# A change to a kernel

A Trainium2 kernel in Tile for eight cores. Each change is traced through the code before it is run; then its result is given, and at the end why.

## The inputs

From the reference program:

~~~python
kernel_name = 'mk_adaln_d1_jaxref_r8_658952'
_drawn_inputs = setup_float32
def setup_float32(seed: int=0):
    np.random.seed(seed)
    _w = jnp.asarray
    def _L0_attn_setup():
        import jax, jax.numpy as jnp
        import numpy as np
        D = 128
        key = jax.random.key(0)
        k0, k1, k2, k3 = jax.random.split(key, 4)
        x = jax.random.normal(k0, (4, 256, D), dtype=jnp.float32)
        Wk = jax.random.normal(k1, (D, D), dtype=jnp.float32) * 0.02
        Wq = jax.random.normal(k2, (D, D), dtype=jnp.float32) * 0.02
        Wv = jax.random.normal(k3, (D, D), dtype=jnp.float32) * 0.02
        return {'x': x, 'Wk': Wk, 'Wq': Wq, 'Wv': Wv}
    _L0_attn_in = _L0_attn_setup()
    def _L0_ffn_setup():
        import jax, jax.numpy as jnp
        import numpy as np
        B, S, H, E, K = (2, 128, 128, 8, 2)
        F = 4 * H
        key = jax.random.key(0)
        ks = jax.random.split(key, 8)
        std = 0.02
        return {'x': jax.random.normal(ks[0], (B, S, H), jnp.float32), 'gate_w': jax.random.normal(ks[1], (E, H), jnp.float32) * (std / np.sqrt(H)), 'gate_bias': jnp.zeros((E,), jnp.float32), 'Wu': jax.random.normal(ks[2], (E, F, H), jnp.float32) * std, 'bu': jnp.zeros((E, F), jnp.float32), 'Wd': jax.random.normal(ks[3], (E, H, F), jnp.float32) * std, 'bd': jnp.zeros((E, H), jnp.float32), 'sWu': jax.random.normal(ks[4], (F, H), jnp.float32) * std, 'sbu': jnp.zeros((F,), jnp.float32), 'sWd': jax.random.normal(ks[5], (H, F), jnp.float32) * std, 'sbd': jnp.zeros((H,), jnp.float32)}
    _L0_ffn_in = _L0_ffn_setup()
    _L0_c = _w((lambda *s: np.random.randn(*s).astype(np.float32) * 0.05)(2, 128))
    _L0_wmod = _w((lambda *s: np.random.randn(*s).astype(np.float32) * 0.05)(128, 6 * 128) * 128 ** (-0.5))
    _d = {'L0_attn_x': _L0_attn_in['x'], 'L0_attn_Wk': _L0_attn_in['Wk'], 'L0_attn_Wq': _L0_attn_in['Wq'], 'L0_attn_Wv': _L0_attn_in['Wv'], 'L0_ffn_gate_w': _L0_ffn_in['gate_w'], 'L0_ffn_gate_bias': _L0_ffn_in['gate_bias'], 'L0_ffn_Wu': _L0_ffn_in['Wu'], 'L0_ffn_bu': _L0_ffn_in['bu'], 'L0_ffn_Wd': _L0_ffn_in['Wd'], 'L0_ffn_bd': _L0_ffn_in['bd'], 'L0_ffn_sWu': _L0_ffn_in['sWu'], 'L0_ffn_sbu': _L0_ffn_in['sbu'], 'L0_ffn_sWd': _L0_ffn_in['sWd'], 'L0_ffn_sbd': _L0_ffn_in['sbd'], 'L0_c': _L0_c, 'L0_wmod': _L0_wmod}
    _x0 = _d['L0_attn_x']
    _d['L0_attn_x'] = jax.random.normal(jax.random.fold_in(jax.random.key(0), 1), (2, 2048, 128), dtype=_x0.dtype)
    del _x0
    return _d
def setup_float32(seed=0):
    import zlib
    import numpy as np
    out = dict(_drawn_inputs(seed))
    spreads = {'L0_ffn_gate_bias': (0.0, 0.352),
     'L0_ffn_bu': (0.0, 0.8),
     'L0_ffn_bd': (0.0, 0.467),
     'L0_ffn_sbu': (0.0, 0.8),
     'L0_ffn_sbd': (0.0, 2.0)}
    factors = {'L0_attn_Wk': 8.0,
     'L0_attn_Wq': 8.0,
     'L0_attn_Wv': 8.0,
     'L0_ffn_gate_w': 5.202,
     'L0_ffn_Wu': 6.016,
     'L0_ffn_Wd': 5.437,
     'L0_ffn_sWu': 8.0,
     'L0_ffn_sWd': 8.0,
     'L0_c': 2.695,
     'L0_wmod': 2.765}
    for name, (base, spread) in spreads.items():
        noise = np.random.default_rng([zlib.crc32(name.encode()), seed]).standard_normal(out[name].shape)
        drawn = base * np.exp(spread * noise) if base else spread * noise
        out[name] = jnp.asarray(drawn.astype(out[name].dtype))
    for name, factor in factors.items():
        out[name] = (out[name] * factor).astype(out[name].dtype)
    return out
def setup_inputs():
    return {k: jnp.asarray(v).astype(jnp.bfloat16) for k, v in setup_float32(0).items()}
~~~

## The kernel

This version passes the check below.

~~~python
import numpy as np
import ml_dtypes
import concourse.bass as bass
from concourse import mybir
from contextlib import ExitStack
BF = mybir.dt.bfloat16
F32 = mybir.dt.float32
I32 = mybir.dt.int32
ALU = mybir.AluOpType
ACTF = mybir.ActivationFunctionType
AX = mybir.AxisListType
NEG = -1e30
def input_shard_spec():
    eight = ("core_a", "core_b", "hbm")
    return {
        "L0_attn_x": ("core_a", None, None),
        "L0_c": ("core_a", None),
        "L0_ffn_Wu": (eight, None, None),
        "L0_ffn_Wd": (eight, None, None),
    }
def _mask_table():
    def tok(i):
        return 256 * (i // 2) + 2 * np.arange(128) + (i % 2)
    t = np.zeros((4, 2, 128, 4, 128), np.float32)
    for j in range(4):
        q = tok(j)
        for i in range(4):
            bad = tok(i)[:, None] > q[None, :]
            t[j, 0, :, i, :] = np.where(bad, NEG, 0.0)
            t[j, 1, :, i, :] = np.where(bad.T, NEG, 0.0)
    return t.reshape(4, 2, 128, 512).astype(ml_dtypes.bfloat16)
def kernel(tc, ins, outs):
    nc = tc.nc
    x = ins["L0_attn_x"][0]
    out = outs[0]
    G8 = [list(range(8))]
    masks = nc.inline_tensor(_mask_table(), name="mask_table")
    with ExitStack() as es:
        cp = es.enter_context(tc.tile_pool(name="cp", bufs=1))
        wp = es.enter_context(tc.tile_pool(name="wp", bufs=3))
        psA = es.enter_context(tc.psum_pool(name="psA", bufs=3))
        psB = es.enter_context(tc.psum_pool(name="psB", bufs=3))
        psO = es.enter_context(tc.psum_pool(name="psO", bufs=2))
        ET = mybir.EngineType
        ALL = {ET.PE, ET.Activation, ET.DVE, ET.Pool, ET.SP}
        manual = ExitStack()
        manual.enter_context(tc.manual_schedule(engines=ALL))
        ident = cp.tile([128, 128], BF, name="ident")
        nc.gpsimd.memset(ident[:], 0.0)
        nc.gpsimd.affine_select(
            out=ident[:], in_=ident[:], compare_op=ALU.not_equal, fill=1.0, base=0,
            pattern=[[-1, 128]], channel_multiplier=1,
        )
        epsT = cp.tile([128, 1], F32, name="epsT")
        nc.gpsimd.memset(epsT[:], 1e-5)
        identP = cp.tile([128, 128], BF, name="identP")
        nc.gpsimd.tensor_scalar(identP[:], ident[:], -1.0 / 128.0, None, ALU.add)
        cT = cp.tile([128, 1], BF, name="cT")
        xg = [cp.tile([128, 4, 128], BF, name=f"xg{g}") for g in range(4)]
        wmod = cp.tile([128, 768], BF, name="wmod")
        wqkv = cp.tile([128, 3, 128], BF, name="wqkv")
        def load_x(eng, g):
            eng.dma_start(
                out=xg[g][:].rearrange("p (b u) d -> p b u d", u=2),
                in_=x[512 * g : 512 * (g + 1), :].rearrange("(b p u) d -> p b u d", p=128, u=2),
            )
        nc.scalar.preload_act_table_set("natural_log_exp_and_others")
        nc.scalar.dma_start(out=cT[:], in_=ins["L0_c"].rearrange("o d -> d o"))
        nc.scalar.dma_start(out=wmod[:], in_=ins["L0_wmod"][:, :])
        nc.scalar.dma_start(out=wqkv[:, 0], in_=ins["L0_attn_Wq"][:, :])
        pid = nc.sync.partition_id()
        jp = pid % 4
        xqb = cp.tile([128, 4, 128], BF, name="xqb")
        nc.sync.dma_start(
            out=xqb[:],
            in_=x[:, :].rearrange("(s b p u) d -> b u p s d", s=4, b=2, u=2)[bass.ds(jp // 2, 1), bass.ds(jp % 2, 1)].rearrange(
                "b u p s d -> (b u p) s d"
            ),
        )
        load_x(nc.sync, 0)
        load_x(nc.sync, 1)
        nc.sync.dma_start(out=wqkv[:, 1], in_=ins["L0_attn_Wk"][:, :])
        mk = cp.tile([128, 512], BF, name="mk")
        nc.sync.dma_start(out=mk[:], in_=masks[bass.ds(jp, 1), 0, :, :].rearrange("o p f -> (o p) f"))
        load_x(nc.sync, 2)
        wun = cp.tile([128, 4, 128], BF, name="wun")
        nc.sync.dma_start(out=wun[:], in_=ins["L0_ffn_Wu"][0].rearrange("(n p) d -> p n d", p=128))
        wdn = cp.tile([128, 512], BF, name="wdn")
        nc.sync.dma_start(out=wdn[:], in_=ins["L0_ffn_Wd"][0])
        load_x(nc.sync, 3)
        swun = cp.tile([128, 4, 128], BF, name="swun")
        nc.sync.dma_start(out=swun[:], in_=ins["L0_ffn_sWu"][:, :].rearrange("(n p) d -> p n d", p=128))
        swdn = cp.tile([128, 512], BF, name="swdn")
        nc.sync.dma_start(out=swdn[:], in_=ins["L0_ffn_sWd"][:, :])
        mkq = cp.tile([128, 512], BF, name="mkq")
        nc.sync.dma_start(out=mkq[:], in_=masks[bass.ds(jp, 1), 1, :, :].rearrange("o p f -> (o p) f"))
        nc.gpsimd.dma_start(out=wqkv[:, 2], in_=ins["L0_attn_Wv"][:, :])
        misc = cp.tile([44, 128], BF, name="misc")
        nc.gpsimd.dma_start(out=misc[0:32, :], in_=ins["L0_ffn_bu"][:, :].rearrange("e (n p) -> (e n) p", p=128))
        nc.gpsimd.dma_start(out=misc[32:36, :], in_=ins["L0_ffn_sbu"][:].rearrange("(n p) -> n p", p=128))
        nc.gpsimd.dma_start(out=misc[36:44, :], in_=ins["L0_ffn_gate_w"][:, :])
        bd9 = cp.tile([9, 128], BF, name="bd9")
        nc.gpsimd.dma_start(out=bd9[0:8, :], in_=ins["L0_ffn_bd"][:, :])
        nc.gpsimd.dma_start(out=bd9[8:9, :], in_=ins["L0_ffn_sbd"][:].unsqueeze(0))
        gbias = cp.tile([128, 8], BF, name="gbias")
        nc.gpsimd.dma_start(out=gbias[:], in_=ins["L0_ffn_gate_bias"][:].unsqueeze(0).to_broadcast([128, 8]))
        ident32 = cp.tile([128, 128], F32, name="ident32")
        nc.gpsimd.tensor_copy(ident32[:], ident[:])
        wt = cp.tile([128, 4, 9], F32, name="wt")
        nc.gpsimd.memset(wt[:, :, 8:9], 0.1)
        def stats(src, pairs, name):
            t = cp.tile([128, pairs, 6], F32, name=f"st_{name}")
            for b in range(pairs):
                nc.vector.bn_stats(t[:, b], src(b).rearrange("p u d -> p d u"))
            return t
        def rstd(t, pairs, name):
            r = cp.tile([128, pairs, 2], F32, name=f"rs_{name}")
            nc.scalar.activation(r[:], t[:, :, 2::3], ACTF.Ln, scale=1.0 / 128.0, bias=epsT[:])
            nc.scalar.activation(r[:], r[:], ACTF.Exp, scale=-0.5)
            return r
        def normalise(eng, dst, src, st, rs, i):
            b, u = divmod(i, 2)
            eng.tensor_scalar(dst, src, st[:, b, 1 + 3 * u : 2 + 3 * u], rs[:, b, u : u + 1], ALU.subtract, ALU.mult)
        wz = cp.tile([128, 512], BF, name="wz")
        nc.vector.memset(wz[:], 0.0)
        pwarm = psA.tile([128, 512], F32, name="pwarm", tag="a")
        def warm(n, w=128):
            for _ in range(n):
                nc.tensor.matmul(pwarm[:, 0:w], lhsT=wz[:, 0:128], rhs=wz[:, 0:w], start=True, stop=True)
        xT = [cp.tile([128, 512], BF, name=f"xT{g}") for g in range(4)]
        V = [cp.tile([128, 4, 129], BF, name=f"V{g}") for g in range(4)]
        for g in range(4):
            nc.vector.memset(V[g][:, :, 128:129], 1.0)
        st = [None] * 4
        rs = [None] * 4
        def kstats(g):
            st[g] = stats(lambda b: xg[g][:, 2 * b : 2 * b + 2, :], 2, f"k{g}")
        def tr4(src):
            pz = psB.tile([128, 512], BF, name="pz", tag="b")
            for i in range(4):
                nc.tensor.transpose(pz[:, i * 128 : (i + 1) * 128], src[:, i], ident[:])
            return pz
        def trw(up, dn):
            pt = psB.tile([128, 1024], BF, name="pt", tag="b")
            for n in range(4):
                nc.tensor.transpose(pt[:, n * 128 : (n + 1) * 128], up[:, n, :], ident[:])
            for n in range(4):
                nc.tensor.transpose(pt[:, 512 + n * 128 : 512 + (n + 1) * 128], dn[:, n * 128 : (n + 1) * 128], ident[:])
            return pt
        ee = cp.tile([128, 3], F32, name="ee")
        warm(7, 512)
        nc.scalar.activation(ee[:, 0:1], cT[:], ACTF.Exp, scale=-1.0)
        nc.vector.tensor_scalar(ee[:, 1:2], ee[:, 0:1], 1.0, None, ALU.add)
        nc.vector.reciprocal(ee[:, 2:3], ee[:, 1:2])
        sc = cp.tile([128, 1], BF, name="sc")
        nc.vector.tensor_tensor(sc[:], ee[:, 2:3], cT[:], ALU.mult)
        sc2 = cp.tile([128, 128], BF, name="sc2")
        nc.vector.tensor_scalar(sc2[:], sc[:].to_broadcast([128, 128]), 2.0, None, ALU.mult)
        pc = psB.tile([128, 8], F32, name="pc", tag="b")
        for n, idx in enumerate((1, 0, 3, 4)):
            nc.tensor.matmul(pc[:, n : n + 1], lhsT=wmod[:, idx * 128 : (idx + 1) * 128], rhs=sc[:], start=True, stop=True)
        mods = cp.tile([128, 4], F32, name="mods")
        nc.vector.tensor_scalar(mods[:, 0:4:3], pc[:, 0:4:3], 1.0, None, ALU.add)
        nc.vector.tensor_copy(mods[:, 1:3], pc[:, 1:3])
        pg = psB.tile([128, 256], F32, name="pg", tag="b")
        nc.tensor.matmul(pg[:, 0:128], lhsT=sc2[:], rhs=wmod[:, 256:384], start=True, stop=True)
        nc.tensor.matmul(pg[:, 128:256], lhsT=sc2[:], rhs=wmod[:, 640:768], start=True, stop=True)
        warm(5)
        TP = cp.tile([128, 128], BF, name="TP")
        nc.vector.tensor_scalar(TP[:], identP[:], mods[:, 0:1], None, ALU.mult)
        sab = cp.tile([128, 128], BF, name="sab")
        nc.gpsimd.tensor_copy(sab[:], mods[:, 1:2].to_broadcast([128, 128]))
        stq = stats(lambda b: xqb[:, 2 * b : 2 * b + 2, :], 2, "q")
        rsq = rstd(stq, 2, "q")
        pw = psB.tile([128, 512], F32, name="pw", tag="b")
        nc.tensor.matmul(pw[:, 0:128], lhsT=wqkv[:, 0], rhs=TP[:], start=True, stop=True)
        nc.tensor.matmul(pw[:, 128:256], lhsT=wqkv[:, 1], rhs=TP[:], start=True, stop=True)
        nc.tensor.matmul(pw[:, 256:257], lhsT=wqkv[:, 0], rhs=sab[:, 0:1], start=True, stop=True)
        AA = cp.tile([128, 257], BF, name="AA")
        nc.scalar.copy(AA[:], pw[:, 0:257])
        gab = cp.tile([128, 256], F32, name="gab")
        gsg = cp.tile([128, 256], F32, name="gsg")
        ga2 = cp.tile([128, 256], F32, name="ga2")
        pgs = cp.tile([128, 256], F32, name="pgs")
        nc.vector.tensor_copy(pgs[:], pg[:])
        nc.vector.scalar_tensor_tensor(ga2[:, 0:128], pgs[:, 0:128], -1.0, pgs[:, 0:128], ALU.mult, ALU.max)
        nc.vector.tensor_scalar(gsg[:, 0:128], pgs[:, 0:128], 0.0, 0.5, ALU.is_ge, ALU.subtract)
        nc.vector.scalar_tensor_tensor(gab[:, 0:128], ga2[:, 0:128], 0.5, gsg[:, 0:128], ALU.max, ALU.mult)
        pM = psB.tile([128, 132], F32, name="pM", tag="b")
        nc.tensor.matmul(pM[:, 0:128], lhsT=AA[:, 0:128], rhs=AA[:, 128:256], start=True, stop=True)
        nc.tensor.matmul(pM[:, 128:129], lhsT=AA[:, 128:256], rhs=AA[:, 256:257], start=True, stop=True)
        M = cp.tile([128, 128], BF, name="M")
        m0 = cp.tile([128, 1], F32, name="m0")
        warm(3)
        pzx0 = tr4(xg[0])
        warm(6)
        zq = cp.tile([128, 4, 128], BF, name="zq")
        for i in range(4):
            r = rsq[:, i // 2, i % 2 : i % 2 + 1]
            if i == 3:
                nc.scalar.mul(zq[:, i], xqb[:, i], r)
            else:
                nc.vector.tensor_scalar(zq[:, i], xqb[:, i], r, None, ALU.mult)
        nc.scalar.mul(M[:], pM[:, 0:128], 1.0 / np.sqrt(128.0))
        nc.scalar.mul(m0[:], pM[:, 128:129], 1.0 / np.sqrt(128.0))
        pwv = psB.tile([128, 256], F32, name="pwv", tag="b")
        nc.tensor.matmul(pwv[:, 0:128], lhsT=TP[:], rhs=wqkv[:, 2], start=True, stop=True)
        nc.tensor.matmul(pwv[:, 128:256], lhsT=sab[:], rhs=wqkv[:, 2], start=True, stop=True)
        pzq = tr4(zq)
        kstats(0)
        zqT = cp.tile([128, 512], BF, name="zqT")
        nc.vector.tensor_copy(zqT[:], pzq[:])
        nc.scalar.copy(xT[0][:], pzx0[:])
        rs[0] = rstd(st[0], 2, "k0")
        WV = cp.tile([128, 128], BF, name="WV")
        nc.vector.tensor_tensor(WV[:], pwv[:, 0:128], gab[:, 0:128], ALU.mult)
        cst = cp.tile([128, 128], F32, name="cst")
        nc.vector.tensor_tensor(cst[:], pwv[:, 128:256], gab[:, 0:128], ALU.mult)
        warm(8)
        pG = psB.tile([128, 512], F32, name="pG", tag="b")
        nc.tensor.matmul(pG[:], lhsT=M[:], rhs=zqT[:], start=True, stop=True)
        G = cp.tile([128, 512], BF, name="G")
        nc.scalar.activation(G[:], pG[:], ACTF.Identity, bias=m0[:])
        xqc = cp.tile([128, 4, 128], F32, name="xqc")
        for s in range(4):
            nc.gpsimd.tensor_tensor(xqc[:, s], xqb[:, s], cst[:], ALU.add)
        nc.gpsimd.tensor_scalar(gsg[:, 128:256], pgs[:, 128:256], 0.0, 0.5, ALU.is_ge, ALU.subtract)
        nc.gpsimd.tensor_tensor(ga2[:, 128:256], pgs[:, 128:256], gsg[:, 128:256], ALU.mult)
        nc.gpsimd.tensor_scalar(ga2[:, 128:256], ga2[:, 128:256], 0.25, 2.0, ALU.max, ALU.mult)
        nc.gpsimd.tensor_tensor(gab[:, 128:256], ga2[:, 128:256], gsg[:, 128:256], ALU.mult)
        def values(g):
            pv_ = psB.tile([128, 4, 128], F32, name="pv_", tag="b")
            for i in range(4):
                nc.tensor.matmul(pv_[:, i], lhsT=xT[g][:, i * 128 : (i + 1) * 128], rhs=WV[:], start=True, stop=True)
            return pv_
        def values_out(g, pv_):
            nc.vector.tensor_tensor(
                V[g][:, :, 0:128], pv_[:], rs[g][:].rearrange("p b u -> p (b u)").unsqueeze(2).to_broadcast([128, 4, 128]), ALU.mult
            )
        poA = psO.tile([128, 2, 129], F32, name="poA", tag="o")
        poB = psO.tile([128, 2, 129], F32, name="poB", tag="o")
        def scores(ps, g, i, W):
            blk = slice(i * 128, (i + 1) * 128)
            nc.tensor.matmul(ps[:, 0:128], lhsT=ident[:], rhs=mk[:, blk], start=True, stop=False)
            nc.tensor.matmul(ps[:, 0:128], lhsT=xT[g][:, blk], rhs=G[:, g * 128 : (g + 1) * 128], start=False, stop=True)
            if W > 128:
                nc.tensor.matmul(ps[:, 128:W], lhsT=xT[g][:, blk], rhs=G[:, (g + 1) * 128 : 512], start=True, stop=True)
        def pv(g, i, pT):
            first, last = (g == 0 and i == 0), i == 3
            for s in range(g, 4):
                po, c = (poA if s < 2 else poB), s % 2
                nc.tensor.matmul(
                    po[:, c], lhsT=pT[:, (s - g) * 128 : (s - g + 1) * 128], rhs=V[g][:, i],
                    start=first and c == 0, stop=(s == g and last and c == 1),
                )
        h2T = cp.tile([128, 512], BF, name="h2T")
        h2T32 = cp.tile([128, 512], F32, name="h2T32")
        x2 = cp.tile([128, 4, 128], F32, name="x2")
        lg = cp.tile([128, 4, 8], F32, name="lg")
        rl = cp.tile([128, 4], F32, name="rl")
        check = []
        sel = cp.tile([128, 4, 8], F32, name="sel")
        bad = cp.tile([128, 4], BF, name="bad")
        def denominators(po, sl):
            good = cp.tile([128, 2], F32, name=f"good{sl.start}")
            nc.vector.tensor_scalar(good[:], po[:, :, 128], 1e-30, None, ALU.is_ge)
            nc.vector.scalar_tensor_tensor(good[:], po[:, :, 128], 1e30, good[:], ALU.is_le, ALU.mult)
            nc.vector.tensor_scalar(bad[:, sl], good[:], -1.0, 1.0, ALU.mult, ALU.add)
        def after(po, h):
            sl = slice(2 * h, 2 * h + 2)
            nc.vector.reciprocal(rl[:, sl], po[:, :, 128])
            check.append(lambda: denominators(po, sl))
            for k in range(2):
                nc.vector.scalar_tensor_tensor(x2[:, 2 * h + k], po[:, k, 0:128], rl[:, 2 * h + k : 2 * h + k + 1], xqc[:, 2 * h + k], ALU.mult, ALU.add)
            st2 = stats(lambda b: x2[:, sl, :], 1, f"x2{h}")
            yield
            rs2 = rstd(st2, 1, f"x2{h}")
            if h == 1:
                dum = cp.tile([128, 2], F32, name="dum")
                nc.scalar.activation(dum[:], rs2[:, 0], ACTF.Gelu)
            yield
            z2 = cp.tile([128, 2, 128], F32, name=f"zz{h}")
            pz2 = [psB.tile([128, 128], F32, name="pz2", tag="b") for k in range(2)]
            for k in range(2):
                normalise(nc.vector, z2[:, k], x2[:, 2 * h + k], st2, rs2, k)
                nc.tensor.transpose(pz2[k][:], z2[:, k], ident32[:])
            for k in range(2):
                c = slice(128 * (2 * h + k), 128 * (2 * h + k + 1))
                nc.vector.tensor_scalar(h2T32[:, c], pz2[k][:], mods[:, 3:4], mods[:, 2:3], ALU.mult, ALU.add)
                (nc.vector.tensor_copy if h == 0 else nc.scalar.copy)(h2T[:, c], h2T32[:, c])
            yield
            pl = psB.tile([128, 2, 8], F32, name="pl", tag="b")
            for k in range(2):
                c = slice(128 * (2 * h + k), 128 * (2 * h + k + 1))
                nc.tensor.matmul(pl[:, k], lhsT=h2T32[:, c], rhs=mT[:, 36:44], start=True, stop=True)
            nc.vector.tensor_tensor(lg[:, sl], pl[:], gbias[:].unsqueeze(1).to_broadcast([128, 2, 8]), ALU.add)
            for k in range(2):
                nc.vector.max(m8[:, 2 * h + k], lg[:, 2 * h + k])
            yield
        m8 = cp.tile([128, 4, 8], F32, name="m8")
        mine = cp.tile([128, 1024], BF, name="mine")
        every = cp.tile([128, 8, 1024], BF, name="every")
        shw = cp.tile([128, 1024], BF, name="shw")
        mT = cp.tile([128, 44], F32, name="mT")
        units = [(g, i) for g in range(4) for i in range(4)]
        pss = {}
        pts = {}
        def unit_scores(n):
            g, i = units[n]
            pss[n] = psA.tile([128, 512], F32, name="ps", tag="a")
            scores(pss[n], g, i, 128 * (4 - g))
        def unit_exp(n):
            g, i = units[n]
            W = 128 * (4 - g)
            pts[n] = wp.tile([128, 512], BF, name="pT", tag="pT", bufs=8)
            nc.scalar.activation(pts[n][:, 0:W], pss[n][:, 0:W], ACTF.Exp, scale=rs[g][:, i // 2, i % 2 : i % 2 + 1])
        def unit_pv(n):
            pv(*units[n], pts[n])
        def unit(n, lag=3):
            if n < 16:
                unit_scores(n)
                unit_exp(n)
            if n >= lag:
                unit_pv(n - lag)
        A = after(poA, 0)
        B = after(poB, 1)
        unit(0)
        kstats(1)
        pz1 = tr4(xg[1])
        nc.vector.tensor_copy(xT[1][:], pz1[:])
        unit(1)
        pv0 = values(0)
        values_out(0, pv0)
        rs[1] = rstd(st[1], 2, "k1")
        unit(2)
        pv1 = values(1)
        kstats(2)
        rs[2] = rstd(st[2], 2, "k2")
        unit(3)
        values_out(1, pv1)
        pz2_ = tr4(xg[2])
        nc.vector.tensor_copy(xT[2][:], pz2_[:])
        unit(4)
        kstats(3)
        rs[3] = rstd(st[3], 2, "k3")
        ptm = trw(wun, wdn)
        nc.vector.tensor_copy(mine[:], ptm[:])
        with tc.collective(replica_groups=G8, shared_outs=[every[:]], sems=1) as cc:
            (recv,) = cc.sems
            inc = cc.remote_dma_broadcast_einops(every[:], mine[:], remote_sem=recv, repeat="R p f -> S p R f")
            cc.wait_inc(recv, inc, acquire=[every[:]])
        unit(5)
        pv2 = values(2)
        values_out(2, pv2)
        unit(6)
        pz3 = tr4(xg[3])
        nc.vector.tensor_copy(xT[3][:], pz3[:])
        unit(7)
        pv3 = values(3)
        values_out(3, pv3)
        unit(8)
        unit(9)
        pm = psB.tile([128, 48], BF, name="pm", tag="b")
        nc.tensor.transpose(pm[:, 0:44], misc[0:44, :], ident[0:44, 0:44])
        nc.vector.tensor_copy(mT[:], pm[:, 0:44])
        unit(10)
        next(A)
        next(A)
        unit(11)
        unit(12)
        pts_ = trw(swun, swdn)
        nc.vector.tensor_copy(shw[:, 0:512], pts_[:, 0:512])
        nc.vector.tensor_scalar(shw[:, 512:1024], pts_[:, 512:1024], 0.1, None, ALU.mult)
        unit(13)
        unit(14)
        unit(15)
        unit(16)
        unit(17)
        next(A)
        unit(18)
        next(B)
        warm(6, 512)
        next(B)
        next(A)
        warm(3, 512)
        next(B)
        a1s = {}
        def up(key, W, bias, c0=0, n=512):
            a1 = wp.tile([128, 4, 512], BF, name="a1", tag="a1")
            for k in range(4):
                pu = psA.tile([128, 512], F32, name="pu", tag="a")
                nc.tensor.matmul(pu[:, 0:n], lhsT=W[:, k * 128 : (k + 1) * 128], rhs=h2T[:, c0 : c0 + n], start=True, stop=True)
                nc.scalar.activation(a1[:, k, 0:n], pu[:, 0:n], ACTF.Gelu, bias=bias[:, k : k + 1])
            a1s[key] = a1
        def down(key, W, slots=4, extra=None):
            a1 = a1s.pop(key)
            py = psO.tile([128, 4, 128], F32, name="py", tag="o")
            for s in range(slots):
                for n in range(4):
                    nc.tensor.matmul(
                        py[:, s], lhsT=a1[:, n, s * 128 : (s + 1) * 128], rhs=W[:, 512 + n * 128 : 512 + (n + 1) * 128],
                        start=(n == 0), stop=(n == 3 and extra is None),
                    )
                if extra is not None:
                    nc.tensor.matmul(py[:, s], lhsT=extra[:, s * 128 : (s + 1) * 128], rhs=bd9[:], start=False, stop=True)
            return py
        acc = cp.tile([128, 4, 128], F32, name="acc")
        th = cp.tile([128, 4, 8], F32, name="th")
        sm = cp.tile([128, 4], F32, name="sm")
        wb = cp.tile([128, 4, 9], BF, name="wb")
        wT = cp.tile([9, 512], BF, name="wT")
        def weights():
            nc.vector.tensor_tensor(sel[:], lg[:], m8[:, :, 1:2].to_broadcast([128, 4, 8]), ALU.is_ge)
            nc.vector.scalar_tensor_tensor(th[:], th[:], 1.0, sel[:], ALU.add, ALU.mult)
            nc.vector.tensor_reduce(sm[:], th[:], AX.X, ALU.add)
            nc.vector.tensor_scalar(sm[:], sm[:], 2e-6, None, ALU.add)
            nc.vector.reciprocal(sm[:], sm[:])
            nc.vector.tensor_tensor(wt[:, :, 0:8], th[:], sm[:].unsqueeze(2).to_broadcast([128, 4, 8]), ALU.mult)
            nc.vector.tensor_copy(wb[:], wt[:])
            pwt = psB.tile([9, 512], BF, name="pwt", tag="b")
            for s in range(4):
                nc.tensor.transpose(pwt[:, s * 128 : (s + 1) * 128], wb[:, s], ident[:])
            nc.vector.tensor_copy(wT[:], pwt[:])
        def accumulate(py, wc):
            for s in range(4):
                nc.vector.scalar_tensor_tensor(acc[:, s], py[:, s], wc[:, s : s + 1], acc[:, s], ALU.mult, ALU.add)
        def W_of(e):
            return shw if e == 8 else every[:, e, :]
        def bias_of(e):
            return mT[:, 4 * e : 4 * e + 4]
        nbad = cp.tile([1, 1], I32, name="nbad")
        onesc = cp.tile([128, 1], BF, name="onesc")
        nc.vector.memset(onesc[:], 1.0)
        up(8, shw, bias_of(8))
        next(B)
        nc.scalar.activation(th[:], lg[:], ACTF.Tanh, scale=0.5)
        up(0, W_of(0), bias_of(0))
        for f in check:
            f()
        weights()
        pn = psB.tile([1, 4], F32, name="pn", tag="b")
        nc.tensor.matmul(pn[:], lhsT=onesc[:], rhs=bad[:], start=True, stop=True)
        nc.vector.tensor_reduce(nbad[:], pn[:], AX.X, ALU.max)
        pysh = down(8, shw, extra=wT)
        nc.vector.tensor_copy(acc[:], pysh[:])
        gbB = cp.tile([128, 128], BF, name="gbB")
        W1 = cp.tile([128, 1024], BF, name="W1")
        wc1 = cp.tile([128, 4], F32, name="wc1")
        for e in range(1, 7):
            up(e, W_of(e), bias_of(e))
            accumulate(down(e - 1, W_of(e - 1)), wt[:, :, e - 1])
            if e == 1:
                nc.vector.tensor_copy(gbB[:], gab[:, 128:256])
                nc.vector.tensor_copy(wc1[:], wt[:, :, 7])
            if e == 2:
                nc.vector.tensor_copy(W1[:, 0:512], every[:, 7, 0:512])
                nc.vector.tensor_tensor(
                    W1[:, 512:1024].rearrange("p (n h) -> p n h", h=128), every[:, 7, 512:1024].rearrange("p (n h) -> p n h", h=128),
                    gbB[:].unsqueeze(1).to_broadcast([128, 4, 128]), ALU.mult,
                )
        b1 = bias_of(7)
        accumulate(down(6, W_of(6)), wt[:, :, 6])
        manual.close()
        def slow():
            sp = cp
            zfT = []
            for g in range(4):
                zf = wp.tile([128, 4, 128], BF, name="zf", tag="zf")
                for i in range(4):
                    normalise(nc.vector, zf[:, i], xg[g][:, i], st[g], rs[g], i)
                pz = tr4(zf)
                t = sp.tile([128, 512], BF, name=f"zfT{g}")
                nc.vector.tensor_copy(t[:], pz[:])
                zfT.append(t)
            one = sp.tile([1, 128], BF, name="one")
            nc.vector.memset(one[:], 1.0)
            for s in range(4):
                Gs = G[:, s * 128 : (s + 1) * 128]
                mx = wp.tile([128, 4], F32, name="mx", tag="mx")
                for g in range(s + 1):
                    ps = psA.tile([128, 512], F32, name="ps", tag="a")
                    nc.tensor.matmul(ps[:], lhsT=Gs, rhs=zfT[g][:], start=True, stop=(g != s))
                    if g == s:
                        nc.tensor.matmul(ps[:], lhsT=ident[:], rhs=mkq[:], start=False, stop=True)
                    nc.vector.reduce_max(mx[:, g : g + 1], ps[:], AX.X)
                negm = wp.tile([128, 1], BF, name="negm", tag="negm")
                nc.vector.tensor_reduce(negm[:], mx[:, 0 : s + 1], AX.X, ALU.max, negate=True)
                pr = psB.tile([1, 128], F32, name="pr", tag="b")
                nc.tensor.matmul(pr[:], lhsT=negm[:], rhs=ident[:], start=True, stop=True)
                nrow = wp.tile([1, 128], BF, name="nrow", tag="nrow")
                nc.vector.tensor_copy(nrow[:], pr[:])
                po = psO.tile([128, 129], F32, name="po", tag="o")
                for g in range(s + 1):
                    for i in range(4):
                        blk = slice(i * 128, (i + 1) * 128)
                        ps = psA.tile([128, 512], F32, name="ps", tag="a")
                        nc.tensor.matmul(ps[:, 0:128], lhsT=zfT[g][:, blk], rhs=Gs, start=True, stop=False)
                        if g == s:
                            nc.tensor.matmul(ps[:, 0:128], lhsT=ident[:], rhs=mk[:, blk], start=False, stop=False)
                        nc.tensor.matmul(ps[:, 0:128], lhsT=one[:], rhs=nrow[:], start=False, stop=True)
                        pT = wp.tile([128, 512], BF, name="pT", tag="pT", bufs=8)
                        nc.scalar.activation(pT[:, 0:128], ps[:, 0:128], ACTF.Exp)
                        nc.tensor.matmul(po[:], lhsT=pT[:, 0:128], rhs=V[g][:, i], start=(g == 0 and i == 0), stop=(g == s and i == 3))
                nc.vector.reciprocal(rl[:, s : s + 1], po[:, 128:129])
                nc.vector.scalar_tensor_tensor(x2[:, s], po[:, 0:128], rl[:, s : s + 1], xqc[:, s], ALU.mult, ALU.add)
            for h in range(2):
                st2 = stats(lambda b: x2[:, 2 * h : 2 * h + 2, :], 1, f"slow{h}")
                rs2 = rstd(st2, 1, f"slow{h}")
                for k in range(2):
                    s = 2 * h + k
                    z2 = wp.tile([128, 128], F32, name="sz2", tag="sz2")
                    normalise(nc.vector, z2[:], x2[:, s], st2, rs2, k)
                    pz = psB.tile([128, 128], F32, name="spz", tag="b")
                    nc.tensor.transpose(pz[:], z2[:], ident32[:])
                    c = slice(s * 128, (s + 1) * 128)
                    nc.vector.tensor_scalar(h2T32[:, c], pz[:], mods[:, 3:4], mods[:, 2:3], ALU.mult, ALU.add)
                    nc.vector.tensor_copy(h2T[:, c], h2T32[:, c])
                    pl = psB.tile([128, 8], F32, name="spl", tag="b")
                    nc.tensor.matmul(pl[:], lhsT=h2T32[:, c], rhs=mT[:, 36:44], start=True, stop=True)
                    nc.vector.tensor_tensor(lg[:, s], pl[:], gbias[:], ALU.add)
                nc.vector.max(m8[:, 2 * h], lg[:, 2 * h])
                nc.vector.max(m8[:, 2 * h + 1], lg[:, 2 * h + 1])
            nc.scalar.activation(th[:], lg[:], ACTF.Tanh, scale=0.5)
            weights()
            for e in [8] + list(range(8)):
                up(e, W_of(e), bias_of(e))
                py = down(e, W_of(e), extra=wT if e == 8 else None)
                if e == 8:
                    nc.vector.tensor_copy(acc[:], py[:])
                else:
                    accumulate(py, wt[:, :, e])
            nc.vector.memset(wc1[:], 0.0)
        nb = nc.values_load(nbad[0:1, 0:1], min_val=0, max_val=512, skip_runtime_bounds_check_because="a count of at most 512 queries")
        with tc.If(nb > 0, preferred_fallthrough_block=False):
            slow()
        manual = ExitStack()
        manual.enter_context(tc.manual_schedule(engines={ET.PE, ET.Activation, ET.DVE}))
        gbc = gab[:, 128:256].unsqueeze(1).to_broadcast([128, 2, 128])
        res = [cp.tile([128, 2, 128], BF, name=f"res{h}") for h in range(2)]
        full = [cp.tile([128, 2, 8, 128], BF, name=f"full{h}") for h in range(2)]
        for h in range(2):
            up(f"half{h}", W1, b1, 256 * h, 256)
            sl = slice(2 * h, 2 * h + 2)
            nc.vector.tensor_tensor(acc[:, sl], acc[:, sl], gbc, ALU.mult)
            nc.vector.tensor_tensor(acc[:, sl], acc[:, sl], x2[:, sl], ALU.add)
        for h in range(2):
            py = down(f"half{h}", W1, 2)
            for k in range(2):
                s = 2 * h + k
                nc.vector.scalar_tensor_tensor(res[h][:, k], py[:, k], wc1[:, s : s + 1], acc[:, s], ALU.mult, ALU.add)
        manual.close()
        with tc.collective(replica_groups=G8, shared_outs=[full[0][:], full[1][:]], sems=2) as cc:
            incs = [
                cc.remote_dma_broadcast_einops(full[h][:], res[h][:], remote_sem=cc.sems[h], repeat="R p s d -> S p s R d")
                for h in range(2)
            ]
            for h in range(2):
                cc.wait_inc(cc.sems[h], incs[h], acquire=[full[h][:]])
        for h in range(2):
            for b in range(2):
                for k in range(2):
                    s = 2 * h + k
                    eng = nc.sync if k == 0 else nc.scalar
                    eng.dma_start(
                        out=out[b, 512 * s : 512 * (s + 1), :].rearrange("(k p u) d -> p k u d", p=128, u=2),
                        in_=full[h][:, k, b * 4 : (b + 1) * 4, :].rearrange("p (k u) d -> p k u d", u=2),
                    )
~~~

## The check

Each version is built for the chip and then run in the instruction-level simulator with its race detector on. The run must end, and the outputs must be finite and agree with the reference within bounds. A version can fail by a data race, a semaphore race, a deadlock, NaN or inf, wrong values, a read of memory that it has not written, or a refusal by the build. The simulator fills memory that was never written with NaN and refuses most reads of bytes that still belong to an earlier tile. Tile gives a tile its slot at its first write; tiles of one tag take their slots in the order in which the code first writes them, while other ready work may be reordered; a deadlock over slots is found when the kernel is built.

## Change 1, to the kernel above

~~~diff
--- before.py
+++ after.py
@@ -258,20 +258,19 @@
         x2 = cp.tile([128, 4, 128], F32, name="x2")
         lg = cp.tile([128, 4, 8], F32, name="lg")
         rl = cp.tile([128, 4], F32, name="rl")
-        check = []
-        sel = cp.tile([128, 4, 8], F32, name="sel")
         bad = cp.tile([128, 4], BF, name="bad")
-        def denominators(po, sl):
-            good = cp.tile([128, 2], F32, name=f"good{sl.start}")
-            nc.vector.tensor_scalar(good[:], po[:, :, 128], 1e-30, None, ALU.is_ge)
-            nc.vector.scalar_tensor_tensor(good[:], po[:, :, 128], 1e30, good[:], ALU.is_le, ALU.mult)
-            nc.vector.tensor_scalar(bad[:, sl], good[:], -1.0, 1.0, ALU.mult, ALU.add)
+        good = cp.tile([128, 4], F32, name="good")
+        nbad = cp.tile([1, 1], I32, name="nbad")
+        onesc = cp.tile([128, 1], BF, name="onesc")
+        nc.vector.memset(onesc[:], 1.0)
         def after(po, h):
             sl = slice(2 * h, 2 * h + 2)
             nc.vector.reciprocal(rl[:, sl], po[:, :, 128])
-            check.append(lambda: denominators(po, sl))
-            for k in range(2):
-                nc.vector.scalar_tensor_tensor(x2[:, 2 * h + k], po[:, k, 0:128], rl[:, 2 * h + k : 2 * h + k + 1], xqc[:, 2 * h + k], ALU.mult, ALU.add)
+            nc.vector.tensor_scalar(good[:, sl], po[:, :, 128], 1e-30, None, ALU.is_ge)
+            nc.vector.scalar_tensor_tensor(x2[:, 2 * h], po[:, 0, 0:128], rl[:, 2 * h : 2 * h + 1], xqc[:, 2 * h], ALU.mult, ALU.add)
+            nc.vector.scalar_tensor_tensor(good[:, sl], po[:, :, 128], 1e30, good[:, sl], ALU.is_le, ALU.mult)
+            nc.vector.scalar_tensor_tensor(x2[:, 2 * h + 1], po[:, 1, 0:128], rl[:, 2 * h + 1 : 2 * h + 2], xqc[:, 2 * h + 1], ALU.mult, ALU.add)
+            nc.vector.tensor_scalar(bad[:, sl], good[:, sl], -1.0, 1.0, ALU.mult, ALU.add)
             st2 = stats(lambda b: x2[:, sl, :], 1, f"x2{h}")
             yield
             rs2 = rstd(st2, 1, f"x2{h}")
@@ -289,6 +288,8 @@
                 nc.vector.tensor_scalar(h2T32[:, c], pz2[k][:], mods[:, 3:4], mods[:, 2:3], ALU.mult, ALU.add)
                 (nc.vector.tensor_copy if h == 0 else nc.scalar.copy)(h2T[:, c], h2T32[:, c])
             yield
+        def gate(h):
+            sl = slice(2 * h, 2 * h + 2)
             pl = psB.tile([128, 2, 8], F32, name="pl", tag="b")
             for k in range(2):
                 c = slice(128 * (2 * h + k), 128 * (2 * h + k + 1))
@@ -296,7 +297,6 @@
             nc.vector.tensor_tensor(lg[:, sl], pl[:], gbias[:].unsqueeze(1).to_broadcast([128, 2, 8]), ALU.add)
             for k in range(2):
                 nc.vector.max(m8[:, 2 * h + k], lg[:, 2 * h + k])
-            yield
         m8 = cp.tile([128, 4, 8], F32, name="m8")
         mine = cp.tile([128, 1024], BF, name="mine")
         every = cp.tile([128, 8, 1024], BF, name="every")
@@ -368,111 +368,35 @@
         next(A)
         unit(11)
         unit(12)
-        pts_ = trw(swun, swdn)
-        nc.vector.tensor_copy(shw[:, 0:512], pts_[:, 0:512])
-        nc.vector.tensor_scalar(shw[:, 512:1024], pts_[:, 512:1024], 0.1, None, ALU.mult)
         unit(13)
         unit(14)
         unit(15)
+        next(A)
         unit(16)
         unit(17)
-        next(A)
         unit(18)
         next(B)
+        pts_ = trw(swun, swdn)
+        pn = psB.tile([1, 4], F32, name="pn", tag="b")
+        nc.tensor.matmul(pn[:], lhsT=onesc[:], rhs=bad[:], start=True, stop=True)
+        nc.vector.tensor_copy(shw[:, 0:512], pts_[:, 0:512])
+        nc.vector.tensor_reduce(nbad[:], pn[:], AX.X, ALU.max)
+        nc.vector.tensor_scalar(shw[:, 512:1024], pts_[:, 512:1024], 0.1, None, ALU.mult)
         warm(6, 512)
         next(B)
-        next(A)
-        warm(3, 512)
         next(B)
-        a1s = {}
-        def up(key, W, bias, c0=0, n=512):
-            a1 = wp.tile([128, 4, 512], BF, name="a1", tag="a1")
-            for k in range(4):
-                pu = psA.tile([128, 512], F32, name="pu", tag="a")
-                nc.tensor.matmul(pu[:, 0:n], lhsT=W[:, k * 128 : (k + 1) * 128], rhs=h2T[:, c0 : c0 + n], start=True, stop=True)
-                nc.scalar.activation(a1[:, k, 0:n], pu[:, 0:n], ACTF.Gelu, bias=bias[:, k : k + 1])
-            a1s[key] = a1
-        def down(key, W, slots=4, extra=None):
-            a1 = a1s.pop(key)
-            py = psO.tile([128, 4, 128], F32, name="py", tag="o")
-            for s in range(slots):
-                for n in range(4):
-                    nc.tensor.matmul(
-                        py[:, s], lhsT=a1[:, n, s * 128 : (s + 1) * 128], rhs=W[:, 512 + n * 128 : 512 + (n + 1) * 128],
-                        start=(n == 0), stop=(n == 3 and extra is None),
-                    )
-                if extra is not None:
-                    nc.tensor.matmul(py[:, s], lhsT=extra[:, s * 128 : (s + 1) * 128], rhs=bd9[:], start=False, stop=True)
-            return py
-        acc = cp.tile([128, 4, 128], F32, name="acc")
-        th = cp.tile([128, 4, 8], F32, name="th")
-        sm = cp.tile([128, 4], F32, name="sm")
-        wb = cp.tile([128, 4, 9], BF, name="wb")
-        wT = cp.tile([9, 512], BF, name="wT")
-        def weights():
-            nc.vector.tensor_tensor(sel[:], lg[:], m8[:, :, 1:2].to_broadcast([128, 4, 8]), ALU.is_ge)
-            nc.vector.scalar_tensor_tensor(th[:], th[:], 1.0, sel[:], ALU.add, ALU.mult)
-            nc.vector.tensor_reduce(sm[:], th[:], AX.X, ALU.add)
-            nc.vector.tensor_scalar(sm[:], sm[:], 2e-6, None, ALU.add)
-            nc.vector.reciprocal(sm[:], sm[:])
-            nc.vector.tensor_tensor(wt[:, :, 0:8], th[:], sm[:].unsqueeze(2).to_broadcast([128, 4, 8]), ALU.mult)
-            nc.vector.tensor_copy(wb[:], wt[:])
-            pwt = psB.tile([9, 512], BF, name="pwt", tag="b")
-            for s in range(4):
-                nc.tensor.transpose(pwt[:, s * 128 : (s + 1) * 128], wb[:, s], ident[:])
-            nc.vector.tensor_copy(wT[:], pwt[:])
-        def accumulate(py, wc):
-            for s in range(4):
-                nc.vector.scalar_tensor_tensor(acc[:, s], py[:, s], wc[:, s : s + 1], acc[:, s], ALU.mult, ALU.add)
-        def W_of(e):
-            return shw if e == 8 else every[:, e, :]
-        def bias_of(e):
-            return mT[:, 4 * e : 4 * e + 4]
-        nbad = cp.tile([1, 1], I32, name="nbad")
-        onesc = cp.tile([128, 1], BF, name="onesc")
-        nc.vector.memset(onesc[:], 1.0)
-        up(8, shw, bias_of(8))
-        next(B)
-        nc.scalar.activation(th[:], lg[:], ACTF.Tanh, scale=0.5)
-        up(0, W_of(0), bias_of(0))
-        for f in check:
-            f()
-        weights()
-        pn = psB.tile([1, 4], F32, name="pn", tag="b")
-        nc.tensor.matmul(pn[:], lhsT=onesc[:], rhs=bad[:], start=True, stop=True)
-        nc.vector.tensor_reduce(nbad[:], pn[:], AX.X, ALU.max)
-        pysh = down(8, shw, extra=wT)
-        nc.vector.tensor_copy(acc[:], pysh[:])
-        gbB = cp.tile([128, 128], BF, name="gbB")
-        W1 = cp.tile([128, 1024], BF, name="W1")
-        wc1 = cp.tile([128, 4], F32, name="wc1")
-        for e in range(1, 7):
-            up(e, W_of(e), bias_of(e))
-            accumulate(down(e - 1, W_of(e - 1)), wt[:, :, e - 1])
-            if e == 1:
-                nc.vector.tensor_copy(gbB[:], gab[:, 128:256])
-                nc.vector.tensor_copy(wc1[:], wt[:, :, 7])
-            if e == 2:
-                nc.vector.tensor_copy(W1[:, 0:512], every[:, 7, 0:512])
-                nc.vector.tensor_tensor(
-                    W1[:, 512:1024].rearrange("p (n h) -> p n h", h=128), every[:, 7, 512:1024].rearrange("p (n h) -> p n h", h=128),
-                    gbB[:].unsqueeze(1).to_broadcast([128, 4, 128]), ALU.mult,
-                )
-        b1 = bias_of(7)
-        accumulate(down(6, W_of(6)), wt[:, :, 6])
         manual.close()
         def slow():
-            sp = cp
             zfT = []
             for g in range(4):
                 zf = wp.tile([128, 4, 128], BF, name="zf", tag="zf")
                 for i in range(4):
                     normalise(nc.vector, zf[:, i], xg[g][:, i], st[g], rs[g], i)
                 pz = tr4(zf)
-                t = sp.tile([128, 512], BF, name=f"zfT{g}")
+                t = cp.tile([128, 512], BF, name=f"zfT{g}")
                 nc.vector.tensor_copy(t[:], pz[:])
                 zfT.append(t)
-            one = sp.tile([1, 128], BF, name="one")
+            one = cp.tile([1, 128], BF, name="one")
             nc.vector.memset(one[:], 1.0)
             for s in range(4):
                 Gs = G[:, s * 128 : (s + 1) * 128]
@@ -515,35 +439,94 @@
                     c = slice(s * 128, (s + 1) * 128)
                     nc.vector.tensor_scalar(h2T32[:, c], pz[:], mods[:, 3:4], mods[:, 2:3], ALU.mult, ALU.add)
                     nc.vector.tensor_copy(h2T[:, c], h2T32[:, c])
-                    pl = psB.tile([128, 8], F32, name="spl", tag="b")
-                    nc.tensor.matmul(pl[:], lhsT=h2T32[:, c], rhs=mT[:, 36:44], start=True, stop=True)
-                    nc.vector.tensor_tensor(lg[:, s], pl[:], gbias[:], ALU.add)
-                nc.vector.max(m8[:, 2 * h], lg[:, 2 * h])
-                nc.vector.max(m8[:, 2 * h + 1], lg[:, 2 * h + 1])
-            nc.scalar.activation(th[:], lg[:], ACTF.Tanh, scale=0.5)
-            weights()
-            for e in [8] + list(range(8)):
-                up(e, W_of(e), bias_of(e))
-                py = down(e, W_of(e), extra=wT if e == 8 else None)
-                if e == 8:
-                    nc.vector.tensor_copy(acc[:], py[:])
-                else:
-                    accumulate(py, wt[:, :, e])
-            nc.vector.memset(wc1[:], 0.0)
         nb = nc.values_load(nbad[0:1, 0:1], min_val=0, max_val=512, skip_runtime_bounds_check_because="a count of at most 512 queries")
         with tc.If(nb > 0, preferred_fallthrough_block=False):
             slow()
         manual = ExitStack()
-        manual.enter_context(tc.manual_schedule(engines={ET.PE, ET.Activation, ET.DVE}))
+        manual.enter_context(tc.manual_schedule(engines=ALL))
+        a1s = {}
+        def up(key, W, bias, c0=0, n=512):
+            a1 = wp.tile([128, 4, 512], BF, name="a1", tag="a1")
+            for k in range(4):
+                pu = psA.tile([128, 512], F32, name="pu", tag="a")
+                nc.tensor.matmul(pu[:, 0:n], lhsT=W[:, k * 128 : (k + 1) * 128], rhs=h2T[:, c0 : c0 + n], start=True, stop=True)
+                nc.scalar.activation(a1[:, k, 0:n], pu[:, 0:n], ACTF.Gelu, bias=bias[:, k : k + 1])
+            a1s[key] = a1
+        def down(key, W, slots=4):
+            a1 = a1s.pop(key)
+            py = psO.tile([128, 4, 128], F32, name="py", tag="o")
+            for s in range(slots):
+                for n in range(4):
+                    nc.tensor.matmul(
+                        py[:, s], lhsT=a1[:, n, s * 128 : (s + 1) * 128], rhs=W[:, 512 + n * 128 : 512 + (n + 1) * 128],
+                        start=(n == 0), stop=(n == 3),
+                    )
+            return py
+        acc = cp.tile([128, 4, 128], F32, name="acc")
+        th = cp.tile([128, 4, 8], F32, name="th")
+        sel = cp.tile([128, 4, 8], F32, name="sel")
+        sm = cp.tile([128, 4], F32, name="sm")
+        wb = cp.tile([128, 4, 9], BF, name="wb")
+        wT = cp.tile([9, 512], BF, name="wT")
+        def weights():
+            nc.vector.tensor_tensor(sel[:], lg[:], m8[:, :, 1:2].to_broadcast([128, 4, 8]), ALU.is_ge)
+            nc.vector.scalar_tensor_tensor(th[:], th[:], 1.0, sel[:], ALU.add, ALU.mult)
+            nc.vector.tensor_reduce(sm[:], th[:], AX.X, ALU.add)
+            nc.vector.tensor_scalar(sm[:], sm[:], 2e-6, None, ALU.add)
+            nc.vector.reciprocal(sm[:], sm[:])
+            nc.vector.tensor_tensor(wt[:, :, 0:8], th[:], sm[:].unsqueeze(2).to_broadcast([128, 4, 8]), ALU.mult)
+            nc.vector.tensor_copy(wb[:], wt[:])
+        def weights_bd():
+            pwt = psB.tile([9, 512], BF, name="pwt", tag="b")
+            for s in range(4):
+                nc.tensor.transpose(pwt[:, s * 128 : (s + 1) * 128], wb[:, s], ident[:])
+            nc.vector.tensor_copy(wT[:], pwt[:])
+            pbd = psB.tile([128, 4, 128], F32, name="pbd", tag="b")
+            for s in range(4):
+                nc.tensor.matmul(pbd[:, s], lhsT=wT[:, s * 128 : (s + 1) * 128], rhs=bd9[:], start=True, stop=True)
+            return pbd
+        def accumulate(py, wc):
+            for s in range(4):
+                nc.vector.scalar_tensor_tensor(acc[:, s], py[:, s], wc[:, s : s + 1], acc[:, s], ALU.mult, ALU.add)
+        def W_of(e):
+            return shw if e == 8 else every[:, e, :]
+        def bias_of(e):
+            return mT[:, 4 * e : 4 * e + 4]
+        up(8, shw, bias_of(8))
+        gate(1)
+        gate(0)
+        nc.scalar.activation(th[:], lg[:], ACTF.Tanh, scale=0.5)
+        up(0, W_of(0), bias_of(0))
+        weights()
+        nc.vector.tensor_copy(acc[:], down(8, shw)[:])
+        gbB = cp.tile([128, 128], BF, name="gbB")
+        W1 = cp.tile([128, 1024], BF, name="W1")
+        wc1 = wt[:, :, 7]
+        b1 = bias_of(7)
+        for e in range(1, 7):
+            up(e, W_of(e), bias_of(e))
+            if e == 1:
+                pbd = weights_bd()
+            accumulate(down(e - 1, W_of(e - 1)), wt[:, :, e - 1])
+            if e == 1:
+                nc.vector.tensor_tensor(acc[:], acc[:], pbd[:], ALU.add)
+                nc.vector.tensor_copy(gbB[:], gab[:, 128:256])
+            if e == 2:
+                nc.vector.tensor_copy(W1[:, 0:512], every[:, 7, 0:512])
+                nc.vector.tensor_tensor(
+                    W1[:, 512:1024].rearrange("p (n h) -> p n h", h=128), every[:, 7, 512:1024].rearrange("p (n h) -> p n h", h=128),
+                    gbB[:].unsqueeze(1).to_broadcast([128, 4, 128]), ALU.mult,
+                )
         gbc = gab[:, 128:256].unsqueeze(1).to_broadcast([128, 2, 128])
         res = [cp.tile([128, 2, 128], BF, name=f"res{h}") for h in range(2)]
         full = [cp.tile([128, 2, 8, 128], BF, name=f"full{h}") for h in range(2)]
+        up("half0", W1, b1, 0, 256)
+        accumulate(down(6, W_of(6)), wt[:, :, 6])
+        up("half1", W1, b1, 256, 256)
         for h in range(2):
-            up(f"half{h}", W1, b1, 256 * h, 256)
             sl = slice(2 * h, 2 * h + 2)
             nc.vector.tensor_tensor(acc[:, sl], acc[:, sl], gbc, ALU.mult)
             nc.vector.tensor_tensor(acc[:, sl], acc[:, sl], x2[:, sl], ALU.add)
-        for h in range(2):
             py = down(f"half{h}", W1, 2)
             for k in range(2):
                 s = 2 * h + k
~~~

### Trace

1. The diff in order.
- `check`, `denominators` and the per-half `good` tiles go. A single `good` [128,4] F32 comes, and `nbad`, `onesc` and its memset move up.
- `after` now does the range tests between its two `x2` writes. The gate logits leave it for `gate(h)`, so it has three yields.
- `trw(swun, swdn)` and the `shw` copies move from after `unit(12)` to after the first `next(B)`, joined by `pn` (tag "b") and the reduction into `nbad`. The third `next(A)` moves to after `unit(15)`; `warm(3, 512)` goes.
- The whole expert phase moves behind `tc.If`. `slow()` now ends at `h2T`.
- The second manual block takes `ALL`. The bias matmul leaves `down` for `weights_bd` (`pwt`, `pbd`, tag "b"). `wc1` becomes a view of `wt`.
- The half pieces are reordered around `accumulate(down(6, ...))`.

2. Generator counts. A is advanced twice after `unit(10)` and once after `unit(15)`: three calls for three yields. B is advanced once after `unit(18)` and twice after `warm(6, 512)`: also three. No StopIteration arises. The third stage of each writes `h2T32` and `h2T`, so all 512 columns exist before `manual.close()`.

3. Is `poA` complete when A starts? `unit(10)` issues `unit_pv(7)`, and units 0..7 are the g=0 and g=1 groups, the only ones with s<2. So yes. For `poB`, `unit(18)` issues `unit_pv(15)` before `next(B)`. Both reads of `po[:, :, 128]` and both `x2` writes are Vector work on data that Tile tracks.

4. Range test values. `good[:, sl]` is written by `is_ge`, then multiplied in place by `is_le`, then inverted into `bad[:, sl]`. With h=0, columns 0:2; with h=1, columns 2:4. `pn` reads `bad[:]` after the first `next(B)`, so both halves are written. Each two-tensor instruction has one PSUM tensor (`po`) and one from SBUF (`good`). `onesc` has its memset before `unit(0)`. `nbad` is written by the `tensor_reduce` before `values_load`.

5. Tag "b", three slots, around the moved code. First writes run `pm`, A's `pz2[0]`, A's `pz2[1]`, `pts_`, `pn`, B's `pz2[0]`, B's `pz2[1]`. `pts_` needs the slot of `pm`, freed by the copy into `mT`. `pn` takes that of A's first `pz2`, freed by its `h2T32` write. B's second `pz2` needs the slot of `pts_`, freed by the 0.1 scaling of `shw`. Could TensorE and VectorE hold each other? VectorE's order is `shw` lower half, `nbad`, `shw` upper half, then B's normalise. The first three need only transposes and `pn`, which precede `warm` on TensorE. No cycle.

6. Third `next(A)` after `unit(15)`. Its normalise needs `rs2`, which ScalarE computes right after `unit(10)`'s exp. Nothing there depends on later TensorE work.

7. Tag "a" and `pwarm`. `pwarm` holds one of three slots until `warm(6, 512)`, its last use now. The sixteen `ps` tiles run in the other two, released by their exps. The `pu` tiles come after the `If`, when all three are free.

8. The `If`. Which names does `slow()` read? `xg`, `st`, `rs`, `G`, `mk`, `mkq`, `V`, `xqc`, `mods`, all written earlier. It writes `x2`, `h2T32`, `h2T`, and no longer refers to `up`, `weights` or `acc`. The logits are computed afterwards by `gate`, from whichever `h2T32` stands, so dropping `lg` and `m8` from `slow()` loses nothing. The former `memset(wc1, 0.0)` guarded against counting expert 7 twice. Now expert 7 is added once on either path.

9. Activation tables. The skipped path leaves Gelu's set, through `dum`; the taken path ends in Ln/Exp. Is the Gelu after the join then evaluated with the wrong set? The Trainium skill's activation pages say that the back end places loads per block and puts one before every activation that needs it. That covers the join.

10. `every`. The only acquire is `cc.wait_inc(recv, inc, acquire=[every[:]])` in the first region. All readers, from `up(0, ...)` on, come later in the code, and `acquire` ties them to it. No increment or wait is changed, and `mine` has no new writer.

11. `gate(1)`, `gate(0)`, then tanh on `lg`. `gate(1)` fills rows 2:4 of `lg` and `m8`, `gate(0)` rows 0:2. `mT` was written after `unit(9)`. On ScalarE tanh precedes the Gelus of `up(0)`; it waits for VectorE's two adds, which wait for `pl` matmuls that TensorE issues before `up(0)`. This closes without a cycle.

12. `weights` and `weights_bd`. `weights` writes `wt[:, :, 0:8]` and `wb`; column 8 is the 0.1 memset. At e=1 `weights_bd` transposes four `wb[:, s]` [128,9] into `pwt` [9,512], copies to `wT`, and multiplies by `bd9` [9,128] into `pbd`, 4 x 128 fp32 = 2048 bytes, one bank. Does `start=True` four times in one bank spoil results? The PSUM page says `first_mm` clears bits and not data, and each column block is a single complete matmul. The order "b" is `pl`, `pl`, `pwt`, `pbd`: three slots suffice, since the first `pl` is freed by the `lg` add.

13. Values. `acc` starts as the shared down product; after expert 0, `acc += pbd` with one PSUM operand. Previously the same product was accumulated inside `down(8, extra=wT)`. Sums agree up to fp32 rounding. `down` now stops at n=3 in every block.

14. Trips of the loop. e=1: `a1` live are 0 and 1 after 8 is popped. e=6: 5 and 6. Then `half0` with 6, and after `down(6)` `half0` with `half1`. Never above three. Tag "o" has two slots, each `py` consumed before the second next one.

15. Tail. The gate multiply of `acc` must follow expert 6: `accumulate(down(6, ...))` stands before the h loop. `W1` is written at e=2 and holds the gated down weights of expert 7; `wc1[:, s : s + 1]` is a stepped [128,1] view like those `accumulate` already takes. `x2` is added once per half.

16. SBUF shrinks or stays level: two [128,2] tiles become one [128,4], and `wc1` loses its tile.

17. Weighing: no certain or possible fault appeared. The riskiest new access is the post-join read of `h2T`/`h2T32`, conditionally rewritten by `slow()`, closed by the code order around `with tc.If(nb > 0, ...)` and Tile's tracking. A pass is forecast, with residual doubt about how the builder treats a second `ALL` manual block after an `If`.

Verdict before the run: it passes the check (chance of passing: 83 in 100).

### Result

The version passed the check.

## Why change 1 passed

A near version deadlocked:

~~~text
concourse.bass_interp.DeadlockException: Deadlock detected!
Tile pz_610 (needed by I-604, BassTileConditionalBlock from kernel.py::442) is waiting for a slot of tag 'b' of pool 'psB' (bufs=3); only 1 of that tag's slots is held (by pt_561), but this control-flow block can't start until as many are free as its body uses.
If the tiles on a line above must be live at the same time, raise bufs= for their tag or give some of them another tag.
Core 0, ins I-1029, InstMatmult from kernel.py::451 deadlocked waiting for instruction I-1001, InstTensorCopy from kernel.py::440 to complete in instruction I-1029
[cut]
~~~

From that version to this one:

~~~diff
--- before.py
+++ after.py
@@ -382,4 +382,5 @@
         nc.vector.tensor_copy(shw[:, 0:512], pts_[:, 0:512])
         nc.vector.tensor_reduce(nbad[:], pn[:], AX.X, ALU.max)
+        nc.vector.tensor_scalar(shw[:, 512:1024], pts_[:, 512:1024], 0.1, None, ALU.mult)
         warm(6, 512)
         next(B)
@@ -495,5 +496,4 @@
         gate(1)
         gate(0)
-        nc.vector.tensor_scalar(shw[:, 512:1024], pts_[:, 512:1024], 0.1, None, ALU.mult)
         nc.scalar.activation(th[:], lg[:], ACTF.Tanh, scale=0.5)
         up(0, W_of(0), bias_of(0))
~~~

The easiest place to break was `pts_` in tag "b" of `psB`, which has `bufs=3`. Change 1 writes it shortly before the `If`, and `slow()` uses the same tag for `pz`, `pr` and `spz`.

What keeps it right is `nc.vector.tensor_scalar(shw[:, 512:1024], pts_[:, 512:1024], 0.1, None, ALU.mult)`, the last reader of `pts_`, placed before `warm(6, 512)`. `pts_` is therefore released ahead of the block. `pn` is released by the `nbad` reduction, and B's two `pz2` tiles by their `h2T32` writes.

The near version put that one line after `gate(0)`, behind the `If`. Its message says that only one slot is held, by `pt_561`, yet the block "can't start until as many are free as its body uses". The slot would be freed only by code after the block, and the block waits for the slot. I-1029, by its place the matmul in `up`, then waits for I-1001, the `h2T` copy inside `slow()`. The rule about a block's slots comes from the message, not from a skill page. Two free slots were not enough.

On a chip. No chip run of this version is shown, and a pass in the simulator leaves that open.

The trace in hindsight. The forecast was right, but no step tested what decided it: whether every tag-"b" tile is released before the `If`. Step 5 came nearest, looking only at the straight-line order.

Step 5 is false where it says "B's second `pz2` needs the slot of `pts_`". `pn`'s slot is freed by the `nbad` reduction, and the near run reached the block with `pt_561` alone held, so both B tiles had been served without it.

Step 7 followed tag "a" up to the `If` without asking the same of "b". Step 17 named `h2T` as the riskiest access, not this slot. The pass settles its doubt over how the builder treats a second `ALL` manual block, for this version. Step 3 miscounts: `after` reads `po[:, :, 128]` three times, in the reciprocal and in the two range tests. Step 1 places the range tests loosely: only the `is_le` test stands between the two `x2` writes, since `is_ge` comes before the first. Step 8's lists leave out `ident`, `ident32` and `epsT`, which `slow()` also reads, and `rl`, which it also writes. None of these slips touches the result, and the other steps stand when recounted.

To carry over. When code is moved across a Tile `If`, check for each pool tag that the block's body uses whether any tile first written before the block has its last reader after it. A slot held that way can keep the block from ever starting, even with other slots free.
